# TensorE step order: attention scores and expert down-projections issued ahead of the GRU candidate matmul

A Trainium2 kernel in raw Bass, reviewed for correctness before it was run.

## The reference

~~~python
import numpy as np
import jax
import jax.numpy as jnp
def _softmax(x, axis=-1):
    return jax.nn.softmax(x, axis=axis)
def _gelu(x):
    return jax.nn.gelu(x, approximate=True)
def _silu(x):
    return jax.nn.silu(x)
def _sigmoid(x):
    return jax.nn.sigmoid(x)
def _layernorm(x, axis=-1, eps=1e-05):
    m = jnp.mean(x, axis=axis, keepdims=True)
    v = jnp.var(x, axis=axis, keepdims=True)
    return (x - m) / jnp.sqrt(v + eps)
def _scatter_add(tgt, idx, src, axis=0):
    return tgt.at[idx].add(src)
def _segment_sum(src, seg, n):
    return jax.ops.segment_sum(src, seg, n)
kernel_name = 'mk_adaln_attn_ffn_d1_seqx_r8_36679a'
def setup_inputs(seed: int=0):
    np.random.seed(seed)
    _w = jnp.asarray
    def _rec_inputs():
        import jax
        import jax.numpy as jnp
        _rk = jax.random.key(seed)
        x = -0.000125 + 0.9999 * jax.random.normal(jax.random.fold_in(_rk, 1), (16, 128, 128), jnp.float32)
        _lenS = 128 - jax.random.randint(jax.random.fold_in(_rk, 7), (16,), 0, max(1, 128 // 4) + 1, jnp.int32)
        _lenS2 = 128 - jax.random.randint(jax.random.fold_in(_rk, 8), (16,), 0, max(1, 128 // 4) + 1, jnp.int32)
        cond_1024 = -0.00493535 + 1.00056 * jax.random.normal(jax.random.fold_in(_rk, 11), (16, 128), jnp.float32)
        return (x, cond_1024)
    x, cond_1024 = _rec_inputs()
    def _L0_cond_setup():
        import jax, jax.numpy as jnp
        import numpy as np
        import math
        N, T, D, H = (64, 64, 128, 128)
        key = jax.random.key(seed)
        k1, k2, k3, k4 = jax.random.split(key, 4)
        x = jax.random.normal(k1, (N, T, D), dtype=jnp.float32)
        h0 = jax.random.normal(k2, (N, H), dtype=jnp.float32)
        Wx = jax.random.normal(k3, (D, 4 * H), dtype=jnp.float32) / math.sqrt(D)
        Wh = jax.random.normal(k4, (H, 4 * H), dtype=jnp.float32) / math.sqrt(H)
        b = jnp.zeros((4 * H,), dtype=jnp.float32)
        return {'x': x, 'h0': h0, 'Wx': Wx, 'Wh': Wh, 'b': b}
    _L0_cond_all = _L0_cond_setup()
    _L0_cond_in = {k: v for k, v in _L0_cond_all.items() if k in ('Wx', 'Wh', 'b')}
    del _L0_cond_all
    def _L0_attn_setup():
        import jax, jax.numpy as jnp
        import numpy as np
        B, L, D = (2, 256, 128)
        H, HD = (16, 64)
        LD = 32
        key = jax.random.key(seed)
        ks = jax.random.split(key, 6)
        s = lambda fan_in: 1.0 / np.sqrt(fan_in)
        x_bld = jax.random.normal(ks[0], (B, L, D), dtype=jnp.float32)
        Wq = jax.random.normal(ks[1], (D, H, HD), dtype=jnp.float32) * s(D)
        Wkv_down = jax.random.normal(ks[2], (D, LD), dtype=jnp.float32) * s(D)
        Wk_up = jax.random.normal(ks[3], (LD, H, HD), dtype=jnp.float32) * s(LD)
        Wv_up = jax.random.normal(ks[4], (LD, H, HD), dtype=jnp.float32) * s(LD)
        Wout = jax.random.normal(ks[5], (H, HD, D), dtype=jnp.float32) * s(H * HD)
        return {'x_bld': x_bld, 'Wq': Wq, 'Wkv_down': Wkv_down, 'Wk_up': Wk_up, 'Wv_up': Wv_up, 'Wout': Wout}
    _L0_attn_all = _L0_attn_setup()
    _L0_attn_in = {k: v for k, v in _L0_attn_all.items() if k in ('Wq', 'Wkv_down', 'Wk_up', 'Wv_up', 'Wout')}
    del _L0_attn_all
    def _L0_cond2_setup():
        import jax, jax.numpy as jnp
        import numpy as np
        INPUT_DIM = 128
        HIDDEN_DIM = 128
        CHUNK_SIZE = 4
        def _linear_params(key, fan_in, fan_out):
            kw, kb = jax.random.split(key)
            bound = 1.0 / np.sqrt(fan_in)
            W = jax.random.uniform(kw, (fan_in, fan_out), jnp.float32, -bound, bound)
            b = jax.random.uniform(kb, (fan_out,), jnp.float32, -bound, bound)
            return (W, b)
        def _gru_forward(x, h0, Wz, bz, Wr, br, Wh, bh, Wp, bp):
            B, T, D = x.shape
            t = jnp.arange(T)
            do_prop = ((t + 1) % CHUNK_SIZE == 0) & (t < T - 1)
            xs = jnp.transpose(x, (1, 0, 2))
            def step(h, inp):
                x_t, prop = inp
                comb = jnp.concatenate([x_t, h], axis=-1)
                z = jax.nn.sigmoid(comb @ Wz + bz)
                r = jax.nn.sigmoid(comb @ Wr + br)
                comb2 = jnp.concatenate([x_t, r * h], axis=-1)
                h_cand = jnp.tanh(comb2 @ Wh + bh)
                h_new = (1.0 - z) * h + z * h_cand
                h_next = jnp.where(prop, jnp.tanh(h_new @ Wp + bp), h_new)
                return (h_next, h_new)
            _, ys = jax.lax.scan(step, h0, (xs, do_prop))
            return jnp.transpose(ys, (1, 0, 2))
        key = jax.random.key(seed)
        ks = jax.random.split(key, 6)
        x = jax.random.normal(ks[0], (64, 64, INPUT_DIM), jnp.float32)
        h0 = jax.random.normal(ks[1], (64, HIDDEN_DIM), jnp.float32)
        Wz, bz = _linear_params(ks[2], INPUT_DIM + HIDDEN_DIM, HIDDEN_DIM)
        Wr, br = _linear_params(ks[3], INPUT_DIM + HIDDEN_DIM, HIDDEN_DIM)
        Wh, bh = _linear_params(ks[4], INPUT_DIM + HIDDEN_DIM, HIDDEN_DIM)
        Wp, bp = _linear_params(ks[5], HIDDEN_DIM, HIDDEN_DIM)
        return {'x': x, 'h0': h0, 'Wz': Wz, 'bz': bz, 'Wr': Wr, 'br': br, 'Wh': Wh, 'bh': bh, 'Wp': Wp, 'bp': bp}
    _L0_cond2_all = _L0_cond2_setup()
    _L0_cond2_in = {k: v for k, v in _L0_cond2_all.items() if k in ('Wz', 'bz', 'Wr', 'br', 'Wh', 'bh', 'Wp', 'bp')}
    del _L0_cond2_all
    def _L0_ffn_setup():
        import jax, jax.numpy as jnp
        import numpy as np
        EMBED_DIM = 128
        HIDDEN_DIM = 512
        NUM_EXPERTS = 8
        TOP_K = 2
        key = jax.random.key(seed)
        k_x, k_g, k_w1, k_w2 = jax.random.split(key, 4)
        x = jax.random.normal(k_x, (2, 64, EMBED_DIM), dtype=jnp.float32)
        gate_w = jax.random.normal(k_g, (NUM_EXPERTS, EMBED_DIM), dtype=jnp.float32) * (1.0 / np.sqrt(EMBED_DIM))
        w1 = jax.random.normal(k_w1, (NUM_EXPERTS, EMBED_DIM, HIDDEN_DIM), dtype=jnp.float32) * np.sqrt(2.0 / EMBED_DIM)
        b1 = jnp.zeros((NUM_EXPERTS, HIDDEN_DIM), dtype=jnp.float32)
        w2 = jax.random.normal(k_w2, (NUM_EXPERTS, HIDDEN_DIM, EMBED_DIM), dtype=jnp.float32) * np.sqrt(2.0 / HIDDEN_DIM)
        b2 = jnp.zeros((NUM_EXPERTS, EMBED_DIM), dtype=jnp.float32)
        return {'x': x, 'gate_w': gate_w, 'w1': w1, 'b1': b1, 'w2': w2, 'b2': b2}
    _L0_ffn_all = _L0_ffn_setup()
    _L0_ffn_in = {k: v for k, v in _L0_ffn_all.items() if k in ('gate_w', 'w1', 'b1', 'w2', 'b2')}
    del _L0_ffn_all
    return {'x': x, 'cond_1024': cond_1024, 'L0_cond_Wx': _L0_cond_in['Wx'], 'L0_cond_Wh': _L0_cond_in['Wh'], 'L0_cond_b': _L0_cond_in['b'], 'L0_attn_Wq': _L0_attn_in['Wq'], 'L0_attn_Wkv_down': _L0_attn_in['Wkv_down'], 'L0_attn_Wk_up': _L0_attn_in['Wk_up'], 'L0_attn_Wv_up': _L0_attn_in['Wv_up'], 'L0_attn_Wout': _L0_attn_in['Wout'], 'L0_cond2_Wz': _L0_cond2_in['Wz'], 'L0_cond2_bz': _L0_cond2_in['bz'], 'L0_cond2_Wr': _L0_cond2_in['Wr'], 'L0_cond2_br': _L0_cond2_in['br'], 'L0_cond2_Wh': _L0_cond2_in['Wh'], 'L0_cond2_bh': _L0_cond2_in['bh'], 'L0_cond2_Wp': _L0_cond2_in['Wp'], 'L0_cond2_bp': _L0_cond2_in['bp'], 'L0_ffn_gate_w': _L0_ffn_in['gate_w'], 'L0_ffn_w1': _L0_ffn_in['w1'], 'L0_ffn_b1': _L0_ffn_in['b1'], 'L0_ffn_w2': _L0_ffn_in['w2'], 'L0_ffn_b2': _L0_ffn_in['b2']}
def reference(x, cond_1024, L0_cond_Wx, L0_cond_Wh, L0_cond_b, L0_attn_Wq, L0_attn_Wkv_down, L0_attn_Wk_up, L0_attn_Wv_up, L0_attn_Wout, L0_cond2_Wz, L0_cond2_bz, L0_cond2_Wr, L0_cond2_br, L0_cond2_Wh, L0_cond2_bh, L0_cond2_Wp, L0_cond2_bp, L0_ffn_gate_w, L0_ffn_w1, L0_ffn_b1, L0_ffn_w2, L0_ffn_b2):
    import jax
    import jax.numpy as jnp
    def _L0_cond_ref(x, h0, Wx, Wh, b):
        import jax, jax.numpy as jnp
        import numpy as np
        import math
        N, T, D, H = (64, 64, 128, 128)
        Hdim = h0.shape[1]
        c0 = jnp.zeros_like(h0)
        xW = jnp.einsum('ntd,dk->tnk', x, Wx) + b
        def step(carry, xw_t):
            prev_h, prev_c = carry
            a = xw_t + prev_h @ Wh
            i = jax.nn.sigmoid(a[:, :Hdim])
            f = jax.nn.sigmoid(a[:, Hdim:2 * Hdim])
            o = jax.nn.sigmoid(a[:, 2 * Hdim:3 * Hdim])
            g = jnp.tanh(a[:, 3 * Hdim:])
            next_c = f * prev_c + i * g
            next_h = o * jnp.tanh(next_c)
            return ((next_h, next_c), next_h)
        _, hs = jax.lax.scan(step, (h0, c0), xW)
        return jnp.transpose(hs, (1, 0, 2))
    def _L0_attn_ref(x_bld, Wq, Wkv_down, Wk_up, Wv_up, Wout):
        import jax, jax.numpy as jnp
        import numpy as np
        B, L, D = (2, 256, 128)
        H, HD = (16, 64)
        LD = 32
        q_blhd = jnp.einsum('bld,dhk->blhk', x_bld, Wq)
        latent_bll = jnp.einsum('bld,dc->blc', x_bld, Wkv_down)
        k_blhd = jnp.einsum('blc,chk->blhk', latent_bll, Wk_up)
        v_blhd = jnp.einsum('blc,chk->blhk', latent_bll, Wv_up)
        attn = jnp.einsum('bqhd,bkhd->bhqk', q_blhd, k_blhd) / jnp.sqrt(jnp.asarray(HD, dtype=x_bld.dtype))
        l = x_bld.shape[1]
        mask = (jnp.arange(l)[None, :] <= jnp.arange(l)[:, None])[None, None]
        neg_inf = jnp.finfo(attn.dtype).min
        attn = jax.nn.softmax(jnp.where(mask, attn, neg_inf), axis=-1)
        y_blhd = jnp.einsum('bhqk,bkhd->bqhd', attn, v_blhd)
        return jnp.einsum('bqhd,hdo->bqo', y_blhd, Wout)
    def _L0_cond2_ref(x, h0, Wz, bz, Wr, br, Wh, bh, Wp, bp):
        import jax, jax.numpy as jnp
        import numpy as np
        INPUT_DIM = 128
        HIDDEN_DIM = 128
        CHUNK_SIZE = 4
        def _linear_params(key, fan_in, fan_out):
            kw, kb = jax.random.split(key)
            bound = 1.0 / np.sqrt(fan_in)
            W = jax.random.uniform(kw, (fan_in, fan_out), jnp.float32, -bound, bound)
            b = jax.random.uniform(kb, (fan_out,), jnp.float32, -bound, bound)
            return (W, b)
        def _gru_forward(x, h0, Wz, bz, Wr, br, Wh, bh, Wp, bp):
            B, T, D = x.shape
            t = jnp.arange(T)
            do_prop = ((t + 1) % CHUNK_SIZE == 0) & (t < T - 1)
            xs = jnp.transpose(x, (1, 0, 2))
            def step(h, inp):
                x_t, prop = inp
                comb = jnp.concatenate([x_t, h], axis=-1)
                z = jax.nn.sigmoid(comb @ Wz + bz)
                r = jax.nn.sigmoid(comb @ Wr + br)
                comb2 = jnp.concatenate([x_t, r * h], axis=-1)
                h_cand = jnp.tanh(comb2 @ Wh + bh)
                h_new = (1.0 - z) * h + z * h_cand
                h_next = jnp.where(prop, jnp.tanh(h_new @ Wp + bp), h_new)
                return (h_next, h_new)
            _, ys = jax.lax.scan(step, h0, (xs, do_prop))
            return jnp.transpose(ys, (1, 0, 2))
        return _gru_forward(x, h0, Wz, bz, Wr, br, Wh, bh, Wp, bp)
    def _L0_ffn_ref(x, gate_w, w1, b1, w2, b2):
        import jax, jax.numpy as jnp
        import numpy as np
        EMBED_DIM = 128
        HIDDEN_DIM = 512
        NUM_EXPERTS = 8
        TOP_K = 2
        orig_shape = x.shape
        xt = x.reshape(-1, EMBED_DIM)
        logits = xt @ gate_w.T
        probs = jax.nn.softmax(logits, axis=-1)
        top_w, top_i = jax.lax.top_k(probs, TOP_K)
        top_w = top_w / (top_w.sum(axis=-1, keepdims=True) + 1e-09)
        h = jnp.einsum('td,ndh->tnh', xt, w1) + b1
        h = jax.nn.gelu(h, approximate=False)
        out_all = jnp.einsum('tnh,nhd->tnd', h, w2) + b2
        sel = jnp.take_along_axis(out_all, top_i[:, :, None], axis=1)
        out = (sel * top_w[:, :, None]).sum(axis=1)
        return out.reshape(orig_shape)
    x = x + _L0_attn_ref(_L0_cond_ref(x, cond_1024, L0_cond_Wx, L0_cond_Wh, L0_cond_b), L0_attn_Wq, L0_attn_Wkv_down, L0_attn_Wk_up, L0_attn_Wv_up, L0_attn_Wout)
    x = x + _L0_ffn_ref(_L0_cond2_ref(x, cond_1024, L0_cond2_Wz, L0_cond2_bz, L0_cond2_Wr, L0_cond2_br, L0_cond2_Wh, L0_cond2_bh, L0_cond2_Wp, L0_cond2_bp), L0_ffn_gate_w, L0_ffn_w1, L0_ffn_b1, L0_ffn_w2, L0_ffn_b2)
    return x
_drawn_inputs = setup_inputs
def setup_inputs(seed=0):
    import zlib
    import numpy as np
    out = dict(_drawn_inputs(seed))
    spreads = {'L0_cond_b': (0.0, 0.1), 'L0_ffn_b1': (0.0, 0.1), 'L0_ffn_b2': (0.0, 0.1)}
    factors = {'L0_attn_Wq': 7.77, 'L0_attn_Wk_up': 6.464, 'L0_cond2_bz': 3.005, 'L0_cond2_br': 20.435}
    for name, (base, spread) in spreads.items():
        noise = np.random.default_rng([zlib.crc32(name.encode()), seed]).standard_normal(out[name].shape)
        drawn = base * np.exp(spread * noise) if base else spread * noise
        out[name] = jnp.asarray(drawn.astype(out[name].dtype))
    for name, factor in factors.items():
        out[name] = (out[name] * factor).astype(out[name].dtype)
    return out
~~~

## The kernel before

This version passed the check below.

Parts that the change does not touch are left out, as marked.

~~~python
import numpy as np
import concourse.bass as bass
from concourse import mybir
from contextlib import ExitStack
B, T, D = 16, 128, 128
H, HD, LD = 16, 64, 32
E, F = 8, 512
GS = 8
TOK = GS * B
NG = T // GS
TB = 16
NBLK = T // TB
HQ = 4
HG = H // HQ
NU = B // 2
FC = F // 128
NEG = -1.0e30
SH = 256.0
SW = 256.0
SP = SH * SW
LAG = 29
O_S, O_T, O_V = 2, 3, 4
O_P = (9, 12)
O_R = (5, 13)
LAST = T + LAG
E_STEP = (0, 0, 1, 2, 2, 3, 4, 4)
NHID = 8
def unit_at(k, o):
    q, u = divmod(k - o, TB)
    return NU * (q - 1) + u if u < NU and 1 <= q <= NBLK else None
def half_at(k):
    for h, o in enumerate(O_P):
        q, r = divmod(k - o, TB)
        if r == 0 and 1 <= q <= NBLK:
            return 2 * (q - 1) + h
    return None
def route_at(k):
    for tg, o in enumerate(O_R):
        q, r = divmod(k - o, TB)
        if r == 0 and 2 <= q <= NBLK + 1:
            return q - 2, tg
    return None
# ... lines 43 to 59 left out
STEPS = LAST + 1 + E
def build(nc, a, out):
# ... lines 62 to 64 left out
    ALU = mybir.AluOpType
    ACT = mybir.ActivationFunctionType
    AX = mybir.AxisListType
    ctx = ExitStack()
    with ctx:
        def sb(name, shape, dt=f32):
            return ctx.enter_context(nc.sbuf_tensor(name, shape, dt))
        def pb(name, shape, dt=f32):
            return ctx.enter_context(nc.psum_tensor(name, shape, dt))
        def sem(name):
            return ctx.enter_context(nc.semaphore(name))
# ... lines 76 to 138 left out
        P = sb("P", [128, 3, 4, 128])
# ... lines 140 to 142 left out
        OT = sb("OT", [128, 2, 4, 4, 32])
# ... lines 144 to 254 left out
        GATE = (slice(0, 3), slice(3, 4))
        HALVES = (0.5, 1.0)
        NCLEAR = 9
        PARTS = (0, 64, 96)
        def S_of(L):
            return pS[:, :].rearrange("p (j t) -> p j t", j=4)[:, :, 0:L]
        V_ = pV[:, 0:256].rearrange("p (j c) -> p j c", j=4)
# ... lines 262 to 295 left out
        def _(pool):
# ... lines 297 to 372 left out
            for k in range(STEPS):
                if k % GS == 0 and GS <= k <= T:
                    split_latents(k // GS - 1)
                n = unit_at(k, O_S)
                if unit_at(k + 1, O_S) is not None and (n is None or n + 1 != unit_at(k + 1, O_S)):
                    spread_queries(unit_at(k + 1, O_S))
                if unit_at(k + 2, O_S) is not None and unit_at(k + 1, O_S) is not None:
                    spread_queries(unit_at(k + 2, O_S))
                if k == 12:
                    split_b2()
                if 28 <= k < 32:
                    split_w1(k - 28)
                if route_at(k) is not None:
                    rank_experts(*route_at(k))
        @block.tensor
        def _(pe):
            def mm(o, lhsT, rhs, start=False, stop=True):
                return nc.tensor.matmul(o, lhsT=lhsT, rhs=rhs, start=start, stop=stop, skip_group_check=True)
            def flat(t):
                return t.rearrange("p a b -> p (a b)")
            def keep_warm(n):
                for _ in range(n):
                    mm(pY[:, :], still[:, 0:128], still[:, :], start=True)
            def bank_c(nq, npj, nr):
                if nq:
                    pe.wait_ge(q_lo, 4 * nq)
                if npj:
                    pe.wait_ge(x1_done, npj)
                if nr:
                    pe.wait_ge(r_copy, 2 * nr)
            def before_c(k):
                nq = len([j for j in range(k) if j % GS == 0 and GS <= j <= T])
                npj = len([j for j in range(k) if half_at(j) is not None])
                nr = len([j for j in range(k) if route_at(j) is not None])
                bank_c(nq, npj, nr)
            def l_fill(G):
                if G:
                    pe.wait_ge(l_tanh, GS * G)
                mm(pL[:, :, :, :].rearrange("p g s b -> p (g s b)"), biasP[:, 0, :], ind[:, :], start=True)
                if G == 0:
                    pe.wait_ge(set_lwx, 2)
                    pe.wait_ge(loaded_x0, 16)
                if G == 1:
                    pe.wait_ge(loaded_x, 16)
                for g in range(4):
                    mm(pL[:, g, :, :].rearrange("p s b -> p (s b)"), lWx[:, g, :], xT[:, G * TOK:(G + 1) * TOK])
            def l_step(t):
                s = t % GS
                if t:
                    pe.wait_ge(l_hi, t)
                for g in range(4):
                    mm(pL[:, g, s, :], lWhi[:, g, :], hhi[:, t, :])
                    mm(pL[:, g, s, :], lWlo[:, g, :], hhi[:, t, :])
                if t:
                    pe.wait_ge(l_lo, t)
                for g in range(4):
                    last = mm(pL[:, g, s, :], lWhi[:, g, :], hlo[:, t, :])
                last.then_inc(l_gates, 1)
            def lat_q(G, k):
                hi, lo = (flat(t[:, GS * G + 1:GS * G + GS + 1, :]) for t in (hhi, hlo))
                pe.wait_ge(l_lo, GS * G + GS)
                if G == 0:
                    pe.wait_ge(set_kvd, 2)
                    pe.wait_ge(set_qk, 1)
                    pe.wait_ge(set_qklo, 1)
                if G:
                    pe.wait_ge(lat_done, G)
                before = len([j for j in range(k) if unit_at(j, O_S) is not None])
                if before:
                    pe.wait_ge(sub_done, before)
                mm(pS[:, 0:TOK], Wkvdhi[:, :], hi, start=True)
                mm(pS[:, 0:TOK], Wkvdhi[:, :], lo)
                mm(pS[:, 0:TOK], Wkvdlo[:, :], hi).then_inc(lat_mm, 1)
                before_c(k)
                for g in range(HG):
                    Y, heads = pC[:, TOK * g:TOK * (g + 1)], slice(128 * g, 128 * (g + 1))
                    mm(Y, Wqkhi[:, heads], hi, start=True)
                    mm(Y, Wqkhi[:, heads], lo)
                    last = mm(Y, Wqklo[:, heads], hi)
                last.then_inc(q_mm, 1)
            def scores(n, k):
                p, u = divmod(n, NU)
                L = keys(p)
                if n == 0:
                    pe.wait_ge(set_mask, 2)
                pe.wait_ge(lat_split, 2 * (2 * p + 2))
                pe.wait_ge(qbd_done, HQ * (n + 1))
                pe.wait_ge(lat_done, min(k // GS, NG))
                if n:
                    pe.wait_ge(sub_done, n)
                mm(S_of(L)[:, :, L - TB:L], ident16[:, :], cmask[:, :, :], start=True)
                for j in range(4):
                    b = 2 * u + j // 2
                    S = S_of(L)[:, j, :]
                    mm(S, flat(qbd[:, n % 2, 0, j, :, :]), lathi[:, b, 0:L])
                    mm(S, flat(qbd[:, n % 2, 0, j, :, :]), latlo[:, b, 0:L])
                    last = mm(S, flat(qbd[:, n % 2, 1, j, :, :]), lathi[:, b, 0:L])
                last.then_inc(s_mm, 1)
            def turn_probs(n):
                pe.wait_ge(exp_done, n + 1)
                if n:
                    pe.wait_ge(on_done, n)
                for j in range(4):
                    last = nc.tensor.transpose(pV[:, 128 * j:128 * (j + 1)], P[:, n % 3, j, :], ident[:, :])
                last.then_inc(pt_mm, 1)
            def values(n):
                p, u = divmod(n, NU)
                pe.wait_ge(pt_done, n + 1)
                pe.wait_ge(latn_done, p + 1)
                for j in range(4):
                    last = mm(V_[:, j, 0:LD + 1], PTs[:, n % 2, j, :], latN[:, 2 * u + j // 2, :], start=(j == 0))
                last.then_inc(o_mm, 1)
            def project(hh, k):
                pe.wait_ge(ot_done, 4 * (hh + 1))
                if hh == 0:
                    pe.wait_ge(set_vo, 1)
                before_c(k)
                for g in range(HG):
                    o = OT[:, hh % 2, :, :, :].rearrange("p u (b g) (c t) -> p u b g c t", g=2, c=2)[:, :, :, g // 2, g % 2, :]
                    last = mm(pC[:, 0:TOK], Wvo[:, g, :], o.rearrange("p u b t -> p (u b) t"), start=(g == 0))
                last.then_inc(proj_mm, 1)
            def g_fill(G):
                if G == 0:
                    pe.wait_ge(set_gru, 9)
                else:
                    pe.wait_ge(g_c, GS * G)
                pe.wait_ge(x1_done, 2 * (G // 2) + 2)
                mm(pG[:, :, :, :].rearrange("p g s b -> p (g s b)"), biasP[:, 1, :], ind[:, :], start=True)
                for g in range(3):
                    mm(pG[:, g, :, :].rearrange("p s b -> p (s b)"), gWx[:, g, :], x1T[:, G * TOK:(G + 1) * TOK])
            def g_step(t):
                s = t % GS
                if t % 4 == 0:
                    pe.wait_ge(g_p, t // 4 + 1)
                    for g in range(2):
                        last = mm(pG[:, g, s, :], gW1[:, g, :], gp)
                else:
                    pe.wait_ge(g_hi, t)
                    for g in range(2):
                        mm(pG[:, g, s, :], gWhi[:, g, :], ghi[:, t - 1, :])
                        mm(pG[:, g, s, :], gWlo[:, g, :], ghi[:, t - 1, :])
                    pe.wait_ge(g_lo, t)
                    for g in range(2):
                        last = mm(pG[:, g, s, :], gWhi[:, g, :], glo[:, t - 1, :])
                last.then_inc(g_rz, 1)
            def g_candidate(t):
                pe.wait_ge(g_rh, t + 1)
                W = gW1 if t % 4 == 0 else gW2
                mm(pG[:, 2, t % GS, :], W[:, 2, :], gRZ[:, 0, :]).then_inc(g_cand, 1)
            def g_propagate(t):
                pe.wait_ge(g_h, t + 1)
                mm(pG[:, 3, (t + 1) % GS, :], gWp[:, :], g8[:, t, :]).then_inc(g_prop, 1)
            def route_x(m, tg, k):
                n = 2 * m + tg
                pe.wait_ge(g_h, TB * m + GS * (tg + 1))
                before_c(k)
                mm(pC[:, 0:E], flat(g8[:, TB * m + GS * tg:TB * m + GS * (tg + 1), :]), gateW[:, :], start=True)
                nc.tensor.transpose(pC[:, 128:256], x1T[:, n * TOK:(n + 1) * TOK], ident[:, :]).then_inc(r_mm, 1)
            def expert_up(m, e, cp):
                n = 2 * (E * m + e) + cp
                if n == 0:
                    pe.wait_ge(set_w1, 12)
                pe.wait_ge(g_lo, TB * (m + 1))
                if n >= 2:
                    pe.wait_ge(gelu, 2 * (n - 1))
                hi, lo = (flat(t[:, TB * m:TB * (m + 1), :]) for t in (ghi, glo))
                for c in range(2):
                    Y, cols = pH[cp][:, 256 * c:256 * (c + 1)], slice(128 * (2 * cp + c), 128 * (2 * cp + c + 1))
                    mm(Y, w1hi[:, e, cols], hi, start=(c == 0))
                    mm(Y, w1hi[:, e, cols], lo)
                    last = mm(Y, w1lo[:, e, cols], hi)
                last.then_inc(up_mm, 1)
            def expert_down(m, e, tg):
                n = 2 * (E * m + e) + tg
                pe.wait_ge(gelu, 4 * (E * m + e + 1))
                if n == 0:
                    pe.wait_ge(set_b2, 9)
                else:
                    pe.wait_ge(acc_done, n)
                Y = pY[:, D * tg:D * (tg + 1)]
                mm(Y, onesP[:, :], b2P[:, D * e:D * (e + 1)], start=True)
                for c in range(FC):
                    last = mm(Y, hid[:, e % NHID, c, TOK * tg:TOK * (tg + 1)], w2[:, e, c, :])
                last.then_inc(down_mm, 1)
            pe.wait_ge(set_still, 1)
            keep_warm(20)
            pe.wait_ge(set_bias, 6)
            pe.wait_ge(set_ind, 1)
            l_fill(0)
            pe.wait_ge(set_hi, 3)
            pe.wait_ge(set_lo, 3)
            for k in range(STEPS):
                t, g = k, k - LAG
                ups, downs = up_at(k), down_at(k)
                if 0 <= g < T:
                    g_step(g)
                if t < T:
                    l_step(t)
                if unit_at(k, O_V) is not None:
                    values(unit_at(k, O_V))
                elif half_at(k) is None and ups:
                    expert_up(*ups.pop(0))
                if half_at(k) is not None:
                    project(half_at(k), k)
                if 0 <= g < T:
                    g_candidate(g)
                if k % GS == 0 and GS <= k <= T:
                    lat_q(k // GS - 1, k)
                if unit_at(k, O_S) is not None:
                    scores(unit_at(k, O_S), k)
                while ups or downs:
                    if downs:
                        expert_down(*downs.pop(0))
                    if ups:
                        expert_up(*ups.pop(0))
                if unit_at(k, O_T) is not None:
                    turn_probs(unit_at(k, O_T))
                if route_at(k) is not None:
                    route_x(*route_at(k), k)
                if k == 1:
                    pe.wait_ge(loaded_fold, 4 * 16)
                    for h in range(H):
                        last = mm(pH[0][:, LD * h:LD * (h + 1)], WqT[:, h, :], WkT[:, h, :], start=True)
                    last.then_inc(fold_qk, 1)
                if k == 2:
                    for h in range(H):
                        q, hg = h % HQ, h // HQ
                        last = mm(pH[1][32 * q:32 * q + 32, D * hg:D * (hg + 1)], WvT[:, h, :], Wout[:, h, :], start=True)
                    last.then_inc(fold_vo, 1)
                if k < 18:
                    keep_warm(0 if k in (1, 2) else 4)
                if t % GS == GS - 1 and t + 1 < T:
                    l_fill((t + 1) // GS)
                if (g + 1) % GS == 0 and 0 <= g + 1 < T:
                    g_fill((g + 1) // GS)
                if 0 <= g < T - 1 and g % 4 == 3:
                    g_propagate(g)
        @block.scalar
        def _(act):
            A = nc.scalar.activation
            act.dma_start(whole(h0T), a["h0T"]).then_inc(loaded_h, 16)
            act.dma_start(xT[:, 0:TOK], a["xT"][:, 0:TOK]).then_inc(loaded_x0, 16)
            for t, name in ((WqT, "WqT"), (WkT, "WkT"), (WvT, "WvT"), (Wout, "Wout")):
                act.dma_start(t, a[name]).then_inc(loaded_fold, 16)
            act.dma_start(xT[:, TOK:], a["xT"][:, TOK:]).then_inc(loaded_x, 16)
            act.wait_ge(loaded_w, 16)
            for g, half in zip(GATE, HALVES):
                A(lWhi[:, g, :], lWh[:, g, :], ACT.Copy, scale=half * SW).then_inc(set_hi, 1)
            act.wait_ge(loaded_h, 16)
            A(hhi[:, 0, :], h0T[:, :], ACT.Copy, scale=SH).then_inc(set_hi, 1)
            act.wait_ge(loaded_lx, 16)
            for g, half in zip(GATE, HALVES):
                A(lWx[:, g, :], lWx[:, g, :], ACT.Copy, scale=half * SP).then_inc(set_lwx, 1)
            act.wait_ge(cleared, 5)
            def setup(k):
                if k == 2:
                    act.wait_ge(loaded_att, 6 * 16)
                    A(Wkvdhi[:, :], Wkvd[:, :, :].rearrange("p q c -> p (q c)"), ACT.Copy, scale=SW).then_inc(set_kvd, 1)
                    A(ident16[:, :], ident[:, :], ACT.Copy).then_inc(set_mask, 1)
                    act.wait_ge(fold_qk, 1)
                    A(Wqkhi[:, :], pH[0][:, :], ACT.Copy, scale=SW / HD ** 0.5).then_inc(set_qk, 1)
                if k == 3:
                    act.wait_ge(fold_vo, 1)
                    A(Wvo[:, :, :].rearrange("p g d -> p (g d)"), pH[1][:, :], ACT.Copy).then_inc(set_vo, 1)
                if k == 20:
                    act.wait_ge(loaded_h, 16)
                    A(gp, h0T[:, :], ACT.Copy).then_inc(g_p, 1)
            def q_copy(G):
                par, t0 = (G // 2) % 2, GS * (G % 2)
                act.wait_ge(q_mm, G + 1)
                if G >= 4:
                    act.wait_ge(qbd_done, HQ * NU * (G // 2 - 1))
                A(qh[:, par, 0, :, :, t0:t0 + GS], pC[:, :].rearrange("p (g s b) -> p b g s", g=HG, b=B),
                  ACT.Copy, scale=1.0 / SP).then_inc(q_hi, 1)
            def exps(n):
                L = keys(n // NU)
                act.wait_ge(sub_done, n + 1)
                A(P[:, n % 3, :, 0:L], P[:, n % 3, :, 0:L], ACT.Exp).then_inc(exp_done, 1)
            def pt_copy(n):
                act.wait_ge(pt_mm, n + 1)
                if n >= 2:
                    act.wait_ge(o_mm, n - 1)
                A(PTs[:, n % 2, :, :].rearrange("p j q -> p (j q)"), pV[:, :], ACT.Copy).then_inc(pt_done, 1)
            def activate(m, e, cp):
                n = 2 * (E * m + e) + cp
                act.wait_ge(up_mm, n + 1)
                if n == 0:
                    act.wait_ge(loaded_moe, 4 * 16)
                if cp == 0 and E * m + e >= NHID:
                    act.wait_ge(down_mm, 2 * (E * m + e - NHID + 1))
                for c in range(2):
                    A(hid[:, e % NHID, 2 * cp + c, :], pH[cp][:, 256 * c:256 * (c + 1)], ACT.Gelu,
                      bias=b1[:, e, 2 * cp + c:2 * cp + c + 1], scale=1.0 / SP).then_inc(gelu, 1)
            for k in range(STEPS):
                t, g = k, k - LAG
                ups = up_at(k)
                if 0 <= g < T:
                    act.wait_ge(g_rz, g + 1)
                    A(gT[:, :, :], pG[:, 0:2, g % GS, :], ACT.Tanh, scale=1.0 / SP).then_inc(g_tanh, 1)
                if t < T:
                    act.wait_ge(l_gates, t + 1)
                    A(lT[:, 0:4, :], pL[:, :, t % GS, :], ACT.Tanh, scale=1.0 / SP).then_inc(l_tanh, 1)
                if unit_at(k, O_S + 1) is not None:
                    exps(unit_at(k, O_S + 1))
                if unit_at(k, O_V) is None and half_at(k) is None and ups:
                    activate(*ups.pop(0))
                if 0 <= g < T:
                    act.wait_ge(g_cand, g + 1)
                    A(gC[:, :], pG[:, 2, g % GS, :], ACT.Tanh, scale=1.0 / SP).then_inc(g_c, 1)
                if t < T:
                    act.wait_ge(l_c, t + 1)
                    A(lC[:, :], lT[:, 4, :], ACT.Tanh, scale=0.5).then_inc(l_tc, 1)
                setup(k)
                if k % GS == 0 and GS <= k <= T:
                    q_copy(k // GS - 1)
                for up in ups:
                    activate(*up)
                if unit_at(k, O_T) is not None:
                    pt_copy(unit_at(k, O_T))
                if route_at(k) is not None:
                    m, tg = route_at(k)
                    act.wait_ge(r_low, 2 * m + tg + 1)
                    A(th[:, :], low[:, :], ACT.Tanh, scale=0.5).then_inc(r_th, 1)
                if 0 <= g < T - 1 and g % 4 == 3:
                    act.wait_ge(g_prop, g // 4 + 1)
                    A(gp, pG[:, 3, (g + 1) % GS, :], ACT.Tanh, scale=1.0 / SP).then_inc(g_p, 1)
        @block.vector
        def _(dve):
            V = nc.vector
            V.memset(whole(still), 0.0).then_inc(set_still, 1)
            V.memset(latN[:, :, 0:LD], 0.0)
            dve.wait_ge(loaded_b, 6 * 16)
            for n in range(2):
                V.tensor_scalar(bias[:, n, :], bias[:, n, :], gscale[:, n:n + 1], None, ALU.mult).then_inc(set_bias, 1)
            dve.wait_ge(set_bias, 2)
            V.tensor_copy(whole(biasP), whole(bias)).then_inc(set_bias, 1)
            dve.wait_ge(set_bias, 3)
            V.tensor_tensor(bias[64:128, :, :], bias[64:128, :, :], biasP[64:128, :, :], ALU.subtract).then_inc(set_bias, 1)
            dve.wait_ge(set_bias, 4)
            V.tensor_copy(biasP[64:128, :, :], bias[64:128, :, :]).then_inc(set_bias, 1)
            dve.wait_ge(set_bias, 5)
            V.tensor_tensor(bias[96:128, :, :], bias[96:128, :, :], biasP[96:128, :, :], ALU.subtract).then_inc(set_lo, 1)
            dve.wait_ge(set_lo, 1)
            V.tensor_copy(biasP[96:128, :, :], bias[96:128, :, :]).then_inc(set_bias, 1)
            dve.wait_ge(set_hi, 3)
            for g, half in zip(GATE, HALVES):
                last = V.scalar_tensor_tensor(lWlo[:, g, :], lWh[:, g, :], half * SW, lWhi[:, g, :], ALU.mult, ALU.subtract)
            last.then_inc(set_lo, 1)
            V.scalar_tensor_tensor(hlo[:, 0, :], h0T[:, :], SH, hhi[:, 0, :], ALU.mult, ALU.subtract).then_inc(set_lo, 1)
            def setup(k):
                if k == 3:
                    dve.wait_ge(set_kvd, 1)
                    V.scalar_tensor_tensor(Wkvdlo[:, :], Wkvd[:, :, :].rearrange("p q c -> p (q c)"), SW, Wkvdhi[:, :],
                                           ALU.mult, ALU.subtract).then_inc(set_kvd, 1)
                    dve.wait_ge(set_qk, 1)
                    V.scalar_tensor_tensor(Wqklo[:, :], pH[0][:, :], SW / HD ** 0.5, Wqkhi[:, :],
                                           ALU.mult, ALU.subtract).then_inc(set_qklo, 1)
                if k == 4:
                    V.tensor_copy(cmask[:, :, :], mask32[:, :].unsqueeze(1).to_broadcast([128, 4, TB])).then_inc(set_mask, 1)
            def lat_copy(G):
                dve.wait_ge(lat_mm, G + 1)
                if G == 0:
                    dve.wait_ge(cleared, NCLEAR)
                V.tensor_scalar(latT[:, :, GS * G:GS * G + GS], pS[:, 0:TOK].rearrange("p (s b) -> p b s", b=B),
                                1.0 / SP, None, ALU.mult).then_inc(lat_done, 1)
            def q_rest(G):
                par, t0 = (G // 2) % 2, GS * (G % 2)
                dve.wait_ge(q_hi, G + 1)
                for g in range(HG):
                    V.scalar_tensor_tensor(qh[:, par, 1, :, g, t0:t0 + GS],
                                           pC[:, TOK * g:TOK * (g + 1)].rearrange("p (s b) -> p b s", b=B), 1.0 / SP,
                                           qh[:, par, 0, :, g, t0:t0 + GS], ALU.mult, ALU.subtract).then_inc(q_lo, 1)
            def turn_latents(p):
                j = p // 2
                rows = slice(32 * j, 32 * j + 32)
                dve.wait_ge(lat_done, 2 * p + 2)
                if p:
                    dve.wait_ge(o_mm, NU * p)
                V.transpose(latN[rows, :, 0:LD], latT[rows, :, 32 * j:32 * j + 32]).then_inc(latn_done, 1)
            def maximum(n):
                dve.wait_ge(s_mm, n + 1)
                V.tensor_reduce(mx[:, :], S_of(keys(n // NU)), AX.X, ALU.max).then_inc(mx_done, 1)
            def subtract(n):
                L = keys(n // NU)
                dve.wait_ge(mx_done, n + 1)
                if n >= 3:
                    dve.wait_ge(pt_mm, n - 2)
                if n == 0:
                    dve.wait_ge(cleared, NCLEAR)
                V.tensor_tensor(P[:, n % 3, :, 0:L], S_of(L), mx[:, :].unsqueeze(2).to_broadcast([128, 4, L]),
                                ALU.subtract).then_inc(sub_done, 1)
            def normalise(n):
                dve.wait_ge(o_mm, n + 1)
                V.reciprocal(rs[:, :].unsqueeze(2), V_[:, :, LD:LD + 1]).then_inc(rs_done, 1)
                dve.wait_ge(rs_done, n + 1)
                V.tensor_tensor(On[:, :, :], V_[:, :, 0:LD], rs[:, :].unsqueeze(2).to_broadcast([128, 4, LD]),
                                ALU.mult).then_inc(on_done, 1)
            def turn_values(n):
                hh, u = divmod(n, 4)
                dve.wait_ge(on_done, n + 1)
                if hh >= 2:
                    dve.wait_ge(proj_mm, hh - 1)
                V.transpose(OT[:, hh % 2, u, :, :], On[:, :, :]).then_inc(ot_done, 1)
            def add_x(hh):
                p, h = divmod(hh, 2)
                dve.wait_ge(proj_mm, hh + 1)
                if hh == 0:
                    dve.wait_ge(loaded_x, 16)
                    dve.wait_ge(loaded_x0, 16)
# ... lines 782 to 830 left out
            for k in range(STEPS):
# ... lines 832 to 839 left out
                if t < T:
# ... lines 841 to 844 left out
                    V.scalar_tensor_tensor(lT[:, 4, :], lP[:, 1, :], 0.5, lP[:, 0, :], ALU.mult, ALU.add).then_inc(l_c, 1)
                if unit_at(k, O_V) is not None:
                    normalise(unit_at(k, O_V))
                if 0 <= g < T:
                    dve.wait_ge(g_c, g + 1)
# ... lines 850 to 864 left out
                setup(k)
                if half_at(k) is not None:
                    add_x(half_at(k))
                if k % GS == 0 and GS <= k <= T:
                    lat_copy(k // GS - 1)
                    q_rest(k // GS - 1)
                if k % TB == 1 and TB < k <= T + 1:
                    turn_latents(k // TB - 1)
                if unit_at(k, O_S) is not None:
                    maximum(unit_at(k, O_S))
                    subtract(unit_at(k, O_S))
                if route_at(k - 1) is not None:
                    route_rest(*route_at(k - 1))
                for down in down_at(k):
                    combine(*down)
                if unit_at(k, O_V) is not None:
                    turn_values(unit_at(k, O_V))
                if route_at(k) is not None:
                    route_first(*route_at(k))
def kernel(**inputs):
# ... lines 885 to 920 left out
    for name, v in arrays.items():
        v = np.ascontiguousarray(v)
        given[f"in_{name}"] = v
        aps[name] = nc.dram_tensor(f"in_{name}", v.shape, mybir.dt.from_np(v.dtype), kind="ExternalInput").ap()
    out = nc.dram_tensor("out", ((NG + 2) * TOK, D), mybir.dt.float32, kind="ExternalOutput").ap()
# ... lines 926 to 930 left out
~~~

## The change

Within each pipelined step, TensorE would otherwise stand idle between the GRU gate matmuls and `g_candidate`, which waits for ACT and DVE to produce r*h. The change fills that gap with independent work. When a step carries both a `values` and a `scores` unit, the scores are issued before the candidate; otherwise one pending `expert_down` is issued there. Total work and all semaphore targets stay the same, and only the order on the TensorE queue changes.

~~~diff
--- before.py
+++ after.py
@@ -573,13 +573,17 @@
                 elif half_at(k) is None and ups:
                     expert_up(*ups.pop(0))
                 if half_at(k) is not None:
                     project(half_at(k), k)
+                if unit_at(k, O_V) is not None and unit_at(k, O_S) is not None:
+                    scores(unit_at(k, O_S), k)
+                elif downs and g < T:
+                    expert_down(*downs.pop(0))
                 if 0 <= g < T:
                     g_candidate(g)
                 if k % GS == 0 and GS <= k <= T:
                     lat_q(k // GS - 1, k)
-                if unit_at(k, O_S) is not None:
+                if unit_at(k, O_V) is None and unit_at(k, O_S) is not None:
                     scores(unit_at(k, O_S), k)
                 while ups or downs:
                     if downs:
                         expert_down(*downs.pop(0))
~~~

## The check

The check is the build for the chip, then a run in the instruction-level simulator with its race detector on. The run must end, and the outputs must be finite and agree with the reference within bounds. The ways it can end:

A. it passes
B. a data race: two accesses to the same memory (SBUF, PSUM or DRAM) that nothing orders, a PSUM bank conflict among them
C. a semaphore race: a wait that different increments can meet, or an increment or clear that is not ordered with a wait and can change what the wait sees
D. deadlock or hang: instructions wait on each other for ever, whether the build finds the cycle, the simulator stops, or the run times out
E. NaN or inf turns up in an output or on the way
F. wrong values: finite, but they differ from the reference by more than the check allows
G. a read of memory that was never written or still holds another tile's data, or an access out of bounds
H. the build refuses the kernel: no space, an operand or instruction that the hardware rules do not allow, or a check of the builder such as low-precision accumulation
I. the chip stops the program with an error

## The review, before the run

The diff touches only the TensorE program. No semaphore, buffer or shape is new. The question is whether every wait in the moved calls can still be met from the earlier position, given that the ACT, DVE and Pool orders are unchanged.

**Which steps move.** `unit_at(k, O_S)` is set for k = 16q+2..16q+9 and `unit_at(k, O_V)` for k = 16q+4..16q+11, with q = 1..8. Both are set for k = 16q+4..16q+9, so scores move early there. The moved call now passes `g_candidate`, and it also passes `lat_q(k // GS - 1, k)`, which is issued when `k % GS == 0 and GS <= k <= T`. The overlap of the two conditions is k = 16q+8, first at k = 24.

**k = 24, the place of least trust.**
- 24-2 = 22 gives q=1, u=6, so `scores(6, 24)` is due. 24-4 = 20 gives u=4, so `values(4)` is due and the early branch is taken.
- `scores` executes `pe.wait_ge(lat_done, min(k // GS, NG))`, which is `lat_done >= 3`.
- In the code shown, `lat_done` rises only in DVE's `lat_copy(G)`, by one per G. `lat_copy(0)` runs at k=8, `lat_copy(1)` at k=16 and `lat_copy(2)` at k=24. The value is therefore 2 on arrival.
- `lat_copy(2)` begins with `dve.wait_ge(lat_mm, G + 1)`, which is `lat_mm >= 3`.
- `lat_mm` rises once per `lat_q`. The third increment comes from `lat_q(2, 24)`, which TensorE now issues after `scores(6, 24)`.

TensorE waits for DVE's `lat_copy(2)`, which waits for a matmul behind TensorE's own wait. Neither can proceed. ACT then stops in `q_copy(2)` on `q_mm >= 3`, since `q_mm` is also signalled by `lat_q(2)`. In the old order `lat_q` came first, so the same wait was satisfiable.

**Could DVE get there another way?** At k=24, `normalise(4)` needs `o_mm >= 5`, which `values(4)` supplies before the scores. `half_at(24)` is None. DVE therefore reaches `lat_copy(2)` and stops there. Nothing shown increments `lat_mm` or `lat_done` elsewhere.

**The wait is not merely too strict.** `lat_q` and `scores` share `pS`. `lat_q(2, 24)` waits only for `before` = 6 subtractions (k = 18..23), which does not cover unit 6. DVE still runs `lat_copy` before `maximum(6)`. Dropping the wait alone would let `lat_q` overwrite unit 6's scores before they are read.

**Does anything fail sooner?** For k < 29, g is negative, so `g_candidate` is not issued. At k = 20..23 there is no `lat_q`, so the TensorE stream equals the old one. Expert work needs GRU outputs and starts later. The program up to k=24 is the one that passed, so no new race, bad value or unwritten read can come first.

**Other moved calls.**
- `scores` at the other early steps: `sub_done >= n` is met by `subtract(n-1)` in step k-1. `qbd_done` comes from Pool's earlier `spread_queries`. At k = 16q+9, `lat_q` was already issued one step before. These are safe.
- Early `expert_down`: `acc_done >= n` for the first down in a step refers to a combine from an earlier step. `gelu >= 4*(E*m+e+1)` depends on `down_at` lagging `up_at`; those definitions are not shown. If the lag were zero, ACT could still be waiting on `g_cand`, but the existing downs-first loop suggests a real lag.
- `pY` and `hid` keep their guards, and `downs.pop(0)` removes the item, so nothing is issued twice.
- At most one down is issued early, so the second down's wait on the first's combine stays after `g_candidate`.
- Shapes, dtypes, PSUM start flags and numerics are unchanged.

The Trainium skill's "Debugging Trainium Hangs" lists an unsatisfiable set of semaphore waits as a kernel-level cause of a hang, which is this pattern.

Chances: A 2%, B 1%, C 1%, D 94%, E 0%, F 1%, G 0%, H 1%, I 0%.

Forecast: D.

## The result

The version deadlocked.

~~~text
DeadlockException: Deadlock detected!
simulate(): machine quiescent with 14 timeline(s) still parked — deadlock:
  core 0 I-10656: parked on SemWait { wait: SyncWait { sync_type: semaphore, id: 149, ant_name: Some("lat_mm"), wait_mode: sem_ge_imm, wait_value: Some(3), wait_reg: None }, receive_overhead_ns: 7 }
  core 0 I-10658: parked on DeviceAcquire { device: Engine { engine: DVE, component: WAIT_STAGE }, role: OTHER, parts: DeviceParts { mask: 65535, mode: 0 } }
  core 0 I-10659: parked on DeviceAcquire { device: Engine { engine: DVE, component: WAIT_STAGE }, role: OTHER, parts: DeviceParts { mask: 65535, mode: 0 } }
  core 0 I-10660: parked on DeviceAcquire { device: Engine { engine: DVE, component: WAIT_STAGE }, role: OTHER, parts: DeviceParts { mask: 65535, mode: 0 } }
  core 0 I-10661: parked on DeviceAcquire { device: Engine { engine: DVE, component: WAIT_STAGE }, role: OTHER, parts: DeviceParts { mask: 65535, mode: 0 } }
  core 0 I-10663: parked on DeviceAcquire { device: Engine { engine: DVE, component: WAIT_STAGE }, role: OTHER, parts: DeviceParts { mask: 65535, mode: 0 } }
  core 0 I-10665: parked on DeviceAcquire { device: Engine { engine: DVE, component: WAIT_STAGE }, role: OTHER, parts: DeviceParts { mask: 65535, mode: 0 } }
  core 0 I-1444: parked on SemWait { wait: SyncWait { sync_type: semaphore, id: 150, ant_name: Some("lat_done"), wait_mode: sem_ge_imm, wait_value: Some(3), wait_reg: None }, receive_overhead_ns: 12 }
  core 0 I-220: parked on SemWait { wait: SyncWait { sync_type: semaphore, id: 150, ant_name: Some("lat_done"), wait_mode: sem_ge_imm, wait_value: Some(3), wait_reg: None }, receive_overhead_ns: 35 }
  core 0 I-222: parked on DeviceAcquire { device: Engine { engine: Pool, component: WAIT_STAGE }, role: OTHER, parts: DeviceParts { mask: 65535, mode: 0 } }
  core 0 I-224: parked on DeviceAcquire { device: Engine { engine: Pool, component: WAIT_STAGE }, role: OTHER, parts: DeviceParts { mask: 65535, mode: 0 } }
  core 0 I-83: parked on SemWait { wait: SyncWait { sync_type: semaphore, id: 180, ant_name: Some("acc_done"), wait_mode: sem_ge_imm, wait_value: Some(15), wait_reg: None }, receive_overhead_ns: 0 }
  core 0 I-8515: parked on SemWait { wait: SyncWait { sync_type: semaphore, id: 153, ant_name: Some("q_mm"), wait_mode: sem_ge_imm, wait_value: Some(3), wait_reg: None }, receive_overhead_ns: 8 }
  core 0 I-8517: parked on DeviceAcquire { device: Engine { engine: Activation, component: WAIT_STAGE }, role: OTHER, parts: DeviceParts { mask: 65535, mode: 0 } }
  Core 0: DVE waits for PE, PE waits for DVE.
[cut]
~~~

## The repair

A later version passed the same check. Against the failing version:

~~~diff
--- before.py
+++ after.py
@@ -568,27 +568,28 @@
                     g_step(g)
                 if t < T:
                     l_step(t)
                 if unit_at(k, O_V) is not None:
                     values(unit_at(k, O_V))
                 elif half_at(k) is None and ups:
                     expert_up(*ups.pop(0))
                 if half_at(k) is not None:
                     project(half_at(k), k)
-                if unit_at(k, O_V) is not None and unit_at(k, O_S) is not None:
+                early_s = unit_at(k, O_V) is not None and unit_at(k, O_S) is not None and k % GS != 0
+                if early_s:
                     scores(unit_at(k, O_S), k)
                 elif downs and g < T:
                     expert_down(*downs.pop(0))
                 if 0 <= g < T:
                     g_candidate(g)
                 if k % GS == 0 and GS <= k <= T:
                     lat_q(k // GS - 1, k)
-                if unit_at(k, O_V) is None and unit_at(k, O_S) is not None:
+                if unit_at(k, O_S) is not None and not early_s:
                     scores(unit_at(k, O_S), k)
                 while ups or downs:
                     if downs:
                         expert_down(*downs.pop(0))
                     if ups:
                         expert_up(*ups.pop(0))
                 if unit_at(k, O_T) is not None:
                     turn_probs(unit_at(k, O_T))
                 if route_at(k) is not None:
~~~

## Which parts matter

Each of these was run through the same check:

- only the part of the repair at lines 577 to 577 (from `if unit_at(k, O_V) is not None and unit_at(k, O_S) is not None:`) of the failing version: deadlocked, as before

## Why

**The fault.** The change puts this branch on TensorE ahead of `g_candidate(g)` and `lat_q(k // GS - 1, k)`:

`if unit_at(k, O_V) is not None and unit_at(k, O_S) is not None:`

Inside `scores` stands `pe.wait_ge(lat_done, min(k // GS, NG))`. At a step that also carries a `lat_q`, this wait can only be met after that step's own `lat_q`.

**The trip.**
- Both units are present at k = 16q+4 to 16q+9. Of these only k = 16q+8 is a multiple of `GS`, and the first is k = 24. There `unit_at(24, O_S)` is 6 and `unit_at(24, O_V)` is 4.
- TensorE's order in step 24 is now `values(4)`, `scores(6, 24)`, `lat_q(2, 24)`. DVE's order is `lat_copy(2)`, then `maximum(6)`.
- `scores(6, 24)` waits for `lat_done >= 3`. DVE has raised it twice, at k = 8 and k = 16. The third increment is that of `lat_copy(2)`.
- `lat_copy(2)` waits for `lat_mm >= 3`. The third increment is that of `lat_q(2, 24)`, which stands behind TensorE's own wait.

So TensorE waits for DVE and DVE waits for TensorE.

**The message.** It shows a wait on `lat_mm` for 3 and two waits on `lat_done` for 3, and it ends "DVE waits for PE, PE waits for DVE." The wait on `q_mm` for 3 is ACT's `q_copy(2)`, a follower, because `q_mm` is also signalled by `lat_q`. The second `lat_done` wait fits Pool's `split_latents(2)` in step 24, whose body is left out. The parked `acc_done` wait for 15 counts expert combines and is not part of the circle. Its owner is not shown.

**What recurs.** The same order would block at k = 40, 56, 72, 88, 104 and 120. At k = 136 there is no `lat_q`, since `k <= T` fails, so that trip is harmless.

**The repair.** Adding `k % GS != 0` to `early_s` keeps scores out of the early place at every step that can carry a `lat_q`. Changing the later test to `unit_at(k, O_S) is not None and not early_s` issues them after `lat_q` instead. This restores the old order of `lat_q` and `scores` at those steps; an `expert_down` that is due there may now be issued early through the `elif`.

It is a cure. The wait protects `pS`, which `lat_q` writes, `lat_copy` reads and `scores` writes again. For unit 6 the latents it needs are covered by the separate wait `lat_split >= 4`.

**Both edits are needed.** The run with only the edit at line 577 deadlocked. By the code, with that edit `early_s` is false at k = 24, and the unchanged later test `unit_at(k, O_V) is None and ...` is also false. `scores(6, 24)` is then never issued. DVE's `maximum(6)` waits for `s_mm >= 7` with only six scores signalled. The next scores call, `scores(7, 25)`, waits for `sub_done >= 7`, which stands behind `maximum(6)`. That is a second circle, not the first one surviving. The message of that run is not printed, so this is derived and not confirmed by its text. The later edit alone would use an undefined `early_s` (not run).

**Not involved.** The early `expert_down` branch stays in the version that passed. Moving scores early at the other steps also stays in it.

## On a chip

By the code, a chip would hang too: the third `lat_mm` increment sits on a matmul that TensorE cannot reach. The Trainium skill's "TensorE: Matmul & The Clock Gate" says TensorE only pulls weight loads ahead and keeps matmuls in program order, so the engine's reordering would not free it. No run on a chip is shown.

## The review in hindsight

The review was right in cause, trip and letter. The deciding step was to look at what the moved `scores` now passes on TensorE, find `lat_q`, and put k = 24 into `min(k // GS, NG)`. That gave a target of 3 against two increments made so far, with the third behind `lat_mm >= 3`. The tool's message shows those two waits and also the `q_mm >= 3` wait that the review predicted for ACT.

Its remark that the wait also guards `pS` explains why the repair restores the order instead of dropping the wait.

One small looseness: it quotes `k <= T` but gives the overlap with `lat_q` as k = 16q+8 without narrowing the q = 1..8 stated before. At q = 8, k = 136 exceeds `T`, no `lat_q` is issued, and that trip would not block. This does not affect the forecast.

## What to carry to other kernels

When a call moves earlier on one engine's queue, list every call it now passes and check, with numbers, whether any wait inside it depends on a signal from one of them, including through another engine. Do this at the steps where rare periodic work falls together with the moved call, because most steps may be harmless. When the move is split over two complementary conditions, change both together: with only one of them changed, this kernel deadlocked again, and by the code a call was then never issued.
